# A change to a kernel

A Trainium2 kernel in Tile for eight cores. Each change is traced through the code before it is run; then its result is given, and at the end why.

## The inputs

From the reference program:

~~~python
kernel_name = 'mk_prb_d1_jaxref_r4_e54384'
_drawn_inputs = setup_float32
def setup_float32(seed: int=0):
    np.random.seed(seed)
    _w = jnp.asarray
    def _L0_attn_setup():
        import jax, jax.numpy as jnp
        import numpy as np
        NUM_HEADS = 16
        ROPE_BASE = 10000.0
        def _rotate_half(x):
            xr = x.reshape(*x.shape[:-1], -1, 2)
            x1, x2 = (xr[..., 0], xr[..., 1])
            return jnp.stack((-x2, x1), axis=-1).reshape(x.shape)
        def _rope(x):
            hd = x.shape[-1]
            n = x.shape[-2]
            inv_freq = 1.0 / ROPE_BASE ** (jnp.arange(0, hd, 2, dtype=jnp.float32) / hd)
            freqs = jnp.outer(jnp.arange(n, dtype=jnp.float32), inv_freq)
            freqs = jnp.repeat(freqs, 2, axis=-1)
            return x * jnp.cos(freqs) + _rotate_half(x) * jnp.sin(freqs)
        key = jax.random.key(0)
        k0, k1, k2 = jax.random.split(key, 3)
        B, N, D = (2, 512, 256)
        X = jax.random.normal(k0, (B, N, D), jnp.float32)
        Wqkv = jax.random.normal(k1, (D, 3 * D), jnp.float32) * D ** (-0.5)
        Wout = jax.random.normal(k2, (D, D), jnp.float32) * D ** (-0.5)
        bout = jnp.zeros((D,), jnp.float32)
        return {'X': X, 'Wqkv': Wqkv, 'Wout': Wout, 'bout': bout}
    _L0_attn_in = _L0_attn_setup()
    def _L0_ffn_setup():
        import jax, jax.numpy as jnp
        import numpy as np
        NUM_TRUE = 8
        NUM_NULL = 2
        NUM_EXPERTS = NUM_TRUE + NUM_NULL
        TOP_K = 2
        key = jax.random.key(0)
        k0, k1, k2 = jax.random.split(key, 3)
        B, S, D = (4, 512, 256)
        inputs = jax.random.normal(k0, (B, S, D), dtype=jnp.float32)
        gate_w = jax.random.normal(k1, (NUM_EXPERTS, D), dtype=jnp.float32) * 0.02
        gate_b = jnp.zeros((NUM_EXPERTS,), dtype=jnp.float32)
        expert_w = jax.random.normal(k2, (NUM_TRUE, D, D), dtype=jnp.float32) * 0.02
        expert_b = jnp.zeros((NUM_TRUE, D), dtype=jnp.float32)
        return {'inputs': inputs, 'gate_w': gate_w, 'gate_b': gate_b, 'expert_w': expert_w, 'expert_b': expert_b}
    _L0_ffn_in = _L0_ffn_setup()
    _d = {'L0_attn_X': _L0_attn_in['X'], 'L0_attn_Wqkv': _L0_attn_in['Wqkv'], 'L0_attn_Wout': _L0_attn_in['Wout'], 'L0_attn_bout': _L0_attn_in['bout'], 'L0_ffn_gate_w': _L0_ffn_in['gate_w'], 'L0_ffn_gate_b': _L0_ffn_in['gate_b'], 'L0_ffn_expert_w': _L0_ffn_in['expert_w'], 'L0_ffn_expert_b': _L0_ffn_in['expert_b']}
    _x0 = _d['L0_attn_X']
    _d['L0_attn_X'] = jax.random.normal(jax.random.fold_in(jax.random.key(0), 1), (2, 2048, 256), dtype=_x0.dtype)
    del _x0
    return _d
def setup_float32(seed=0):
    import zlib
    import numpy as np
    out = dict(_drawn_inputs(seed))
    spreads = {'L0_attn_bout': (0.0, 0.1), 'L0_ffn_gate_b': (0.0, 0.1), 'L0_ffn_expert_b': (0.0, 0.1)}
    factors = {}
    for name, (base, spread) in spreads.items():
        noise = np.random.default_rng([zlib.crc32(name.encode()), seed]).standard_normal(out[name].shape)
        drawn = base * np.exp(spread * noise) if base else spread * noise
        out[name] = jnp.asarray(drawn.astype(out[name].dtype))
    for name, factor in factors.items():
        out[name] = (out[name] * factor).astype(out[name].dtype)
    return out
def setup_inputs():
    return {k: jnp.asarray(v).astype(jnp.bfloat16) for k, v in setup_float32(0).items()}
~~~

## The kernel

This version passes the check below. Parts that the changes do not touch are left out, as marked.

~~~python
import contextlib
import numpy as np
import ml_dtypes
import concourse.bass as bass
import concourse.tile as tile
from concourse import mybir
F32 = mybir.dt.float32
BF16 = mybir.dt.bfloat16
ALU = mybir.AluOpType
ACTF = mybir.ActivationFunctionType
AX = mybir.AxisListType
N = 2048
D = 256
GROUPS = [list(range(8))]
PIECES = [(0, 512), (512, 512), (1024, 512), (1536, 384), (1920, 128)]
HEAT = 1150
BIG = float(np.float32(3.0e38).astype(ml_dtypes.bfloat16))
LIMIT = (4.0 * 60.0) ** 2
SUBS = [(0, 0, 256), (0, 256, 256), (1, 512, 512), (2, 1024, 512), (3, 1536, 384), (4, 1920, 128)]
def input_shard_spec():
    return {"L0_attn_X": ("core_a", None, None)}
def _tables():
# ... lines 23 to 26 left out
    rope = np.tile(half, (4, 1)).astype(ml_dtypes.bfloat16)
    i = np.arange(128)
    ident = np.eye(128, dtype=np.float32)
    tri = np.where(i[None, :] >= i[:, None], BIG, 0.0).astype(np.float32)
# ... lines 31 to 70 left out
def kernel(tc: tile.TileContext, ins: dict, outs: list) -> None:
    nc = tc.nc
    ET = mybir.EngineType
# ... lines 74 to 85 left out
    scratch = nc.dram_tensor("c_scratch", [8, 512], BF16)
    st = contextlib.ExitStack()
    with st:
        const = st.enter_context(tc.tile_pool(name="const", bufs=1))
        work = st.enter_context(tc.tile_pool(name="work", bufs=2))
        ppool = st.enter_context(tc.tile_pool(name="ppool", bufs=5))
        ps_s = st.enter_context(tc.psum_pool(name="ps_s", bufs=1))
        ps_o = st.enter_context(tc.psum_pool(name="ps_o", bufs=1))
        ps_m = st.enter_context(tc.psum_pool(name="ps_m", bufs=2))
        st.enter_context(tc.manual_schedule())
        X = const.tile([128, 16, 256], BF16, name="X")
        xv = x_d[0, :, :].rearrange("(n p) d -> p n d", p=128)
        cst = const.tile([128, 650], BF16, name="cst")
        rope = const.tile([128, N], BF16, name="rope")
        wfull = const.tile([128, 2, 3, 4, 64], BF16, name="wfull")
        warm = const.tile([128, 1], F32, name="warm")
        wsrc = const.tile([128, 512], BF16, name="wsrc")
        VA = const.tile([128, 16, 4, 32], BF16, name="VA")
        woutp = const.tile([128, 4, 256], BF16, name="woutp")
        xo = const.tile([128, 4, 256], BF16, name="xo")
        gw = const.tile([10, 256], BF16, name="gw")
        gb = const.tile([128, 10], BF16, name="gb")
        ebias = const.tile([9, 256], BF16, name="ebias")
        ew = const.tile([128, 8, 2, 256], BF16, name="ew")
# ... lines 110 to 125 left out
        osend = [const.tile([128, 2, 512], BF16, name="osend%d" % c) for c in range(3)]
        for c in range(3):
            nc.vector.memset(osend[c][:], 0.0)
        gs = nc.sync.partition_id() % 4
# ... lines 130 to 141 left out
        ident = cst[:, 0:128]
        fold = cst[:, 128:256]
        tri = cst[:, 256:384]
# ... lines 145 to 148 left out
        wps = ps_o.tile([128, 512], F32, name="OT")
        def dummy(n):
            for _ in range(n):
                nc.tensor.matmul(wps[:], lhsT=wsrc[:, 0:128], rhs=wsrc[:], start=True, stop=True)
        dummy(14)
        wqk = const.tile([128, 2, 8, 2, 8, 2], BF16, name="wqk")
        wv = const.tile([128, 2, 64], BF16, name="wv")
        def wslice(s, g):
            return wfull[:, :, s, bass.ds(g, 1), :].squeeze(2)
        def wprep_act(s, g):
            r = wslice(s, g)
            nc.scalar.copy(out=wqk[:, :, 4 * s:4 * s + 4, 0].rearrange("p k h i t -> p k h (i t)"), in_=r.rearrange("p k (h i) -> p k h i", h=4))
            rt = r.rearrange("p k (h i t) -> p k h i t", h=4, t=2)
            nc.scalar.mul(out=wqk[:, :, 4 * s:4 * s + 4, 1, :, 0], in_=rt[:, :, :, :, 1], mul=-1.0)
            nc.scalar.copy(out=wqk[:, :, 4 * s:4 * s + 4, 1, :, 1], in_=rt[:, :, :, :, 0])
        wqk_f = wqk[:].rearrange("p k a b c d -> p k (a b c d)")
        XT = const.tile([128, 2, N], BF16, name="XT")
        QK = const.tile([128, 2, N], BF16, name="QK")
        KT = const.tile([128, N], BF16, name="KT")
        QT = QK[:, 0, :]
        stats = const.tile([128, 16, 6], F32, name="stats")
        mv = const.tile([128, 16, 2], F32, name="mv")
        rstd = const.tile([128, 16], F32, name="rstd")
        nmr = const.tile([128, 16], F32, name="nmr")
        ve = const.tile([128, 16], F32, name="ve")
        mhalf = const.tile([128, 4], F32, name="mhalf")
        nc.vector.memset(mhalf[:], -0.5)
        def rows(i):
            return X[:, i, :]
        def ln_stats(i0, n):
            for i in range(i0, i0 + n):
                nc.vector.bn_stats(out=stats[:, i, :], in_=rows(i))
            for i in range(i0, i0 + n):
                nc.vector.bn_aggr(out=mv[:, i, :], in_=stats[:, i, :])
        def ln_rstd(i0, n):
            nc.vector.tensor_scalar(out=ve[:, i0:i0 + n], in0=mv[:, i0:i0 + n, 1], scalar1=1e-5, scalar2=None, op0=ALU.add)
            nc.gpsimd.tensor_tensor(out=rstd[:, i0:i0 + n], in0=ve[:, i0:i0 + n], in1=mhalf[:, 0:n], op=ALU.pow)
        def ln_dve(i, dst):
            nc.vector.tensor_scalar(out=dst, in0=rows(i), scalar1=mv[:, i, 0:1], scalar2=rstd[:, i:i + 1], op0=ALU.subtract, op1=ALU.mult)
        def ln_pool(i0, n, dst):
            nc.gpsimd.tensor_tensor(out=nmr[:, i0:i0 + n], in0=mv[:, i0:i0 + n, 0], in1=rstd[:, i0:i0 + n], op=ALU.mult)
            nc.gpsimd.tensor_scalar(out=nmr[:, i0:i0 + n], in0=nmr[:, i0:i0 + n], scalar1=-1.0, scalar2=None, op0=ALU.mult)
            for i in range(i0, i0 + n):
                nc.gpsimd.tensor_scalar(out=dst[:, i - i0, :], in0=rows(i), scalar1=rstd[:, i:i + 1], scalar2=nmr[:, i:i + 1], op0=ALU.mult, op1=ALU.add)
        def transposes(src, n):
            tp = ps_m.tile([128, 2, 128 * n], BF16, name="misc")
            for j in range(n):
                for k in range(2):
                    nc.tensor.transpose(tp[:, k, 128 * j:128 * j + 128], src[:, j, 128 * k:128 * k + 128], ident)
            return tp
        def proj(dst, s, t0, tw):
            for k in range(2):
                nc.tensor.matmul(dst, lhsT=wqk_f[:, k, 128 * s:128 * s + 128], rhs=XT[:, k, t0:t0 + tw], start=(k == 0), stop=(k == 1))
        def vproj(n0, n):
            vp = ps_m.tile([128, n, 64], F32, name="misc")
            for j in range(n):
                for k in range(2):
                    nc.tensor.matmul(vp[:, j, :], lhsT=XT[:, k, 128 * (n0 + j):128 * (n0 + j) + 128], rhs=wv[:, k, :], start=(k == 0), stop=(k == 1))
            return vp
        def vcopy(vp, n0, n):
            nc.vector.tensor_copy(out=VA[:, n0:n0 + n, :, 0:16], in_=vp[:].rearrange("p j (h i) -> p j h i", h=4))
        def ropemul(s, ps, t0, tw):
            nc.vector.tensor_tensor(out=QK[:, s, t0:t0 + tw], in0=ps, in1=rope[:, t0:t0 + tw], op=ALU.mult)
        stats_done = [0]
        def stats_gen(n0, xn):
            ln_stats(n0, 2)
            yield 0.95, 0, 1
            ln_stats(n0 + 2, 2)
            ln_rstd(n0, 4)
            ln_pool(n0, 4, xn)
            stats_done[0] += 1
            yield 1.0, 0, 1
        def chunk_gen(t0, xn):
            n0, tw = t0 // 128, 512
            for hf in range(2):
                tp = transposes(xn[:, 2 * hf:2 * hf + 2, :], 2)
                nc.vector.tensor_copy(out=XT[:, :, t0 + 256 * hf:t0 + 256 * hf + 256], in_=tp[:])
                yield 0.35, 0.25, 1
            pk = ps_m.tile([128, tw], F32, name="misc")
            proj(pk[:], 1, t0, tw)
            ropemul(1, pk[:], t0, tw)
            yield 0.6, 0.5, 1
            pf = ps_m.tile([128, tw], F32, name="misc")
            nc.tensor.matmul(pf[:], lhsT=fold, rhs=QK[:, 1, t0:t0 + tw], start=True, stop=True)
            nc.vector.tensor_copy(out=KT[:, t0:t0 + tw], in_=pf[:])
            yield 0.6, 0.25, 1
            pq = ps_m.tile([128, tw], F32, name="misc")
            proj(pq[:], 0, t0, tw)
            ropemul(0, pq[:], t0, tw)
            yield 0.6, 0.5, 1
            vp = vproj(n0, 4)
            vcopy(vp, n0, 4)
            yield 0.35, 0.3, 1
        every = {pi: const.tile([128, 8, PIECES[pi][1]], BF16, name="every%d" % pi) for pi in (3, 4)}
        orecv = [const.tile([128, 8, 128], BF16, name="orecv%d" % c) for c in range(3)]
        y_all = [const.tile([128, 8, 256], BF16, name="y_all%d" % c) for c in range(3)]
        f_last = const.tile([128, 8, 256], BF16, name="f_last")
        f_mine = const.tile([128, 4, 256], BF16, name="f_mine")
        turn = [0]
        def next_stream():
            turn[0] += 1
            return "s%d" % (turn[0] % 3)
        def gather(dst, src):
            with tc.collective(replica_groups=GROUPS, shared_outs=[dst], sems=1, stream=next_stream()) as cc:
                (recv,) = cc.sems
                cc.remote_dma_broadcast_einops(dst, src, remote_sem=recv, repeat="R p f -> S p R f")
                cc.wait_inc(recv, 16, acquire=[dst])
        def exchange(dst, src):
            with tc.collective(replica_groups=GROUPS, shared_outs=[dst], sems=1, stream=next_stream()) as cc:
                (recv,) = cc.sems
                cc.remote_dma_broadcast_einops(dst, src, remote_sem=recv, rearrange="R p S f -> S p R f")
                cc.wait_inc(recv, 16, acquire=[dst])
        def finish_gen(pi, osb):
            q0, qw = PIECES[pi]
            nt = qw // 128
            lt = ps_m.tile([128, nt, 4], F32, name="misc")
            for j in range(nt):
                nc.tensor.matmul(lt[:, j, :], lhsT=osb[:, 128 * j:128 * j + 128], rhs=sel, start=True, stop=True)
            rl = work.tile([128, 4, 4, 1], F32, name="rl")
            nc.vector.reciprocal(out=rl[:, 0:nt, :, 0], in_=lt[:])
            rx = work.tile([128, 4, 4, 32], BF16, name="rx")
            nc.vector.tensor_copy(out=rx[:, 0:nt], in_=rl[:, 0:nt].to_broadcast([128, nt, 4, 32]))
            yield 0.6, 0.2, 1
            rb = ps_m.tile([128, 512], F32, name="misc")
            for j in range(nt):
                nc.tensor.matmul(rb[:, 128 * j:128 * j + 128], lhsT=rx[:, j].rearrange("p h i -> p (h i)"), rhs=ident, start=True, stop=True)
            if pi < 3:
                nc.vector.tensor_tensor(out=osend[pi][:, bass.ds(bdve, 1), :].squeeze(1), in0=osb[:], in1=rb[:], op=ALU.mult)
                exchange(orecv[pi][:], osend[pi][:].rearrange("p b (g f) -> p (b g) f", g=4))
            else:
                otn = work.tile([128, 512], BF16, name="otn")
                nc.vector.tensor_tensor(out=otn[:, 0:qw], in0=osb[:, 0:qw], in1=rb[:, 0:qw], op=ALU.mult)
                gather(every[pi][:], otn[:, 0:qw])
            yield 0.6, 0.2, 1
        def own_gen(c):
            while not f_done[0]:
                yield 0, 0, 1
            w = ps_m.tile([128, 256], F32, name="misc")
            for r in range(8):
                nc.tensor.matmul(w[:], lhsT=orecv[c][:, r, :], rhs=woutp[:, r % 4, :], start=(r == 0), stop=(r == 7))
            y = work.tile([128, 256], BF16, name="y_own")
            nc.vector.tensor_tensor(out=y[:], in0=w[:], in1=f_mine[:, c, :], op=ALU.add)
            gather(y_all[c][:], y[:])
            for b in range(2):
                nc.sync.dma_start(out=out_d[b, 512 * c:512 * c + 512, :].rearrange("(g p) d -> p g d", p=128), in_=y_all[c][:, 4 * b:4 * b + 4, :])
            yield 0.35, 0.9, 1
        def out_tile(pi, j, y, w):
            q0, qw = PIECES[pi]
            jc = (q0 + 128 * j) // 128 % 4
            for b in range(2):
                for gg in range(4):
                    nc.tensor.matmul(w[:, b, :], lhsT=every[pi][:, 4 * b + gg, 128 * j:128 * j + 128], rhs=woutp[:, gg, :], start=(gg == 0), stop=(gg == 3))
            nc.vector.tensor_tensor(out=y[:, j], in0=w, in1=f_last[:, jc:jc + 5:4, :], op=ALU.add)
            nc.sync.dma_start(out=out_d[:, q0 + 128 * j:q0 + 128 * j + 128, :].rearrange("b p d -> p b d"), in_=y[:, j])
        def out_gen(pi):
            nt = PIECES[pi][1] // 128
            y = work.tile([128, nt, 2, 256], BF16, name="y%d" % nt)
            for j in range(nt):
                w = ps_m.tile([128, 2, 256], F32, name="misc")
                out_tile(pi, j, y, w[:])
                yield 0.6, 0.9, 1
        def ffn_gen():
            while stats_done[0] < 2:
                yield 0, 0, 1
            mvo = const.tile([128, 4, 2], F32, name="mvo")
            rso = const.tile([128, 4], F32, name="rso")
            nc.gpsimd.tensor_copy(out=mvo[:], in_=mv[:].rearrange("p (c g) s -> p c g s", g=4)[:, :, bass.ds(gpool, 1), :].squeeze(2))
            nc.gpsimd.tensor_copy(out=rso[:], in_=rstd[:].rearrange("p (c g) -> p c g", g=4)[:, :, bass.ds(gpool, 1)].squeeze(2))
            xnT = const.tile([128, 2, 512], BF16, name="xnT")
            xrT = const.tile([128, 2, 512], BF16, name="xrT")
# ... lines 319 to 321 left out
            gp = ps_m.tile([128, 2, 10], BF16, name="misc")
            for k in range(2):
                nc.tensor.transpose(gp[:, k, :], gw[:, 128 * k:128 * k + 128], ident[0:10, 0:10])
            gwT = const.tile([128, 2, 10], BF16, name="gwT")
            nc.vector.tensor_copy(out=gwT[:], in_=gp[:])
            yield 0.1, 0.1, 1
            lp = ps_m.tile([128, 5, 10], F32, name="misc")
# ... lines 329 to 333 left out
            lraw = const.tile([128, 5, 10], F32, name="lraw")
            nc.vector.tensor_copy(out=lraw[:], in_=lp[:])
            lg = const.tile([128, 4, 10], F32, name="lg")
            lm = const.tile([128, 4, 10], F32, name="lm")
            top = const.tile([128, 4, 8], F32, name="top")
            rep = const.tile([128, 4, 10], F32, name="rep")
            pool = nc.gpsimd
            pool.tensor_tensor(out=lm[:], in0=lraw[:, 4:5, :].to_broadcast([128, 4, 10]), in1=mvo[:, :, 0:1].to_broadcast([128, 4, 10]), op=ALU.mult)
            pool.tensor_tensor(out=lm[:], in0=lraw[:, 0:4, :], in1=lm[:], op=ALU.subtract)
            pool.tensor_tensor(out=lm[:], in0=lm[:], in1=rso[:].unsqueeze(2).to_broadcast([128, 4, 10]), op=ALU.mult)
            pool.tensor_tensor(out=lg[:], in0=lm[:], in1=gb[:].unsqueeze(1).to_broadcast([128, 4, 10]), op=ALU.add)
            yield 0.1, 0.0, 2
            for j in range(4):
                nc.vector.max(out=top[:, j, :], in_=lg[:, j, :])
            pe = const.tile([128, 4, 10], F32, name="pe")
# ... lines 349 to 354 left out
            nc.scalar.activation(out=pe[:], in_=pe[:], func=ACTF.Exp)
            pool.tensor_tensor(out=pe[:], in0=pe[:], in1=rep[:], op=ALU.mult)
            yield 0.5, 0, 2
            den = const.tile([128, 4, 1], F32, name="den")
            dz = const.tile([128, 4, 1], F32, name="dz")
            nc.vector.reduce_sum(out=den[:], in_=pe[:, :, 0:8], axis=AX.X)
            nc.vector.scalar_tensor_tensor(out=dz[:], in0=den[:], scalar=0.0, in1=den[:], op0=ALU.is_equal, op1=ALU.add)
            nc.vector.reciprocal(out=dz[:], in_=dz[:])
            cw = const.tile([128, 4, 8], BF16, name="cw")
            pool.tensor_tensor(out=cw[:], in0=pe[:, :, 0:8], in1=dz[:].to_broadcast([128, 4, 8]), op=ALU.mult)
            cT = const.tile([9, 512], BF16, name="cT")
            pool.memset(cT[:], 1.0)
            yield 0.5, 0, 2
            cp = ps_m.tile([8, 512], BF16, name="misc")
            for j in range(4):
                nc.tensor.transpose(cp[:, 128 * j:128 * j + 128], cw[:, j, :], ident)
            nc.vector.tensor_copy(out=cT[0:8, :], in_=cp[:])
            nc.sync.dma_start(out=scratch[:, :], in_=cT[0:8, :])
            cb = const.tile([128, 8, 512], BF16, name="cb")
            for e in range(0, 8, 4):
                nc.sync.dma_start(out=cb[:, e:e + 4], in_=scratch[e:e + 4, :].partition_broadcast(128))
            yield 0.35, 0.3, 4
            while not done_chunks[0]:
                yield 0, 0, 1
            for k in range(2):
                nc.sync.dma_start(out=xnT[:, k, :].rearrange("p (c t) -> p c t", c=4), in_=XT[:, k, :].rearrange("p (c g t) -> p c g t", c=4, g=4)[:, :, bass.ds(gs, 1), :].squeeze(2))
            yield 0, 0, 3
            xs = const.tile([128, 8, 2, 512], BF16, name="xs")
            def scale(j, e0, eng):
                t = slice(128 * j, 128 * j + 128)
                eng.tensor_tensor(out=xs[:, e0:e0 + 4, :, t], in0=xnT[:, :, t].unsqueeze(1).to_broadcast([128, 4, 2, 128]), in1=cb[:, e0:e0 + 4, t].unsqueeze(2).to_broadcast([128, 4, 2, 128]), op=ALU.mult)
            scale(2, 4, pool)
            scale(3, 4, pool)
            scale(0, 0, nc.vector)
            yield 0.6, 0, 1
            for j in range(4):
                fp = ps_m.tile([128, 256], F32, name="misc")
                nc.tensor.matmul(fp[:], lhsT=cT[:, 128 * j:128 * j + 128], rhs=ebias[:], start=True, stop=False)
                for e in range(8):
                    for k in range(2):
                        nc.tensor.matmul(fp[:], lhsT=xs[:, e, k, 128 * j:128 * j + 128], rhs=ew[:, e, k, :], start=False, stop=(e == 7 and k == 1))
                    if e == 1 and j < 2:
                        scale(j, 4, nc.vector)
                    if e == 5 and j < 3:
                        scale(j + 1, 0, nc.vector)
                    yield 0.6 * (e == 1 and j < 2 or e == 5 and j < 3), 0.27, 0
                nc.vector.tensor_tensor(out=f_mine[:, j, :], in0=fp[:], in1=xo[:, j, :], op=ALU.add)
                yield 0.35, 0.0, 1
            gather(f_last[:], f_mine[:, 3, :])
            f_done[0] = True
            yield 0, 0, 1
        flag = const.tile([1, 1], mybir.dt.int32, name="flag")
        bound = const.tile([128, 4, 2], F32, name="bound")
        def guard_gen():
            def square(c):
                sq = work.tile([128, 2, 512], BF16, name="sq")
                v = QK[:, 0, 512 * c:512 * c + 512]
                nc.gpsimd.tensor_tensor(out=sq[:, 0], in0=v, in1=v, op=ALU.mult)
                v = KT[:, 512 * c:512 * c + 512]
                nc.gpsimd.tensor_tensor(out=sq[:, 1], in0=v, in1=v, op=ALU.mult)
                return sq
            def largest(c, sq):
                np_ = ps_m.tile([128, 4, 2, 4], F32, name="misc")
                for j in range(4):
                    for t in range(2):
                        nc.tensor.matmul(np_[:, j, t, :], lhsT=sq[:, t, 128 * j:128 * j + 128], rhs=own, start=True, stop=True)
                nc.vector.reduce_max(out=bound[:, c, :], in_=np_[:].rearrange("p j t h -> p t j h"), axis=AX.XY)
            sq0 = square(0)
            sq1 = square(1)
            yield 0, 0, 5
            largest(0, sq0)
            yield 0.2, 0.4, 1
            largest(1, sq1)
            yield 0.2, 0.4, 1
            for c in (2, 3):
                while chunks_done[0] < c - 1:
                    yield 0, 0, 1
                sq = square(c)
                yield 0, 0, 3
                largest(c, sq)
                yield 0.2, 0.4, 1
            bm = const.tile([128, 2], BF16, name="bm")
            nc.vector.reduce_max(out=bm[:], in_=bound[:].rearrange("p c t -> p t c"), axis=AX.X)
            bp = ps_m.tile([1, 2, 128], F32, name="misc")
            for t in range(2):
                nc.tensor.matmul(bp[:, t, :], lhsT=bm[:, t:t + 1], rhs=ident, start=True, stop=True)
            b2 = const.tile([1, 2], F32, name="b2")
            nc.vector.reduce_max(out=b2[:], in_=bp[:], axis=AX.X)
            nc.vector.tensor_scalar(out=flag[:], in0=b2[:, 0:1], scalar1=b2[:, 1:2], scalar2=LIMIT, op0=ALU.mult, op1=ALU.is_gt)
            yield 0.5, 0.1, 2
        def true_max_path(g, osbs):
            lowhot = const.tile([128, 2], F32, name="lowhot")
            nc.vector.tensor_copy(out=lowhot[:], in_=cst[:, 648:650])
            for t0 in range(0, N, 512):
                p = ps_m.tile([128, 512], F32, name="misc")
                nc.tensor.matmul(p[:], lhsT=fold16, rhs=QT[:, t0:t0 + 512], start=True, stop=True)
                nc.vector.tensor_copy(out=QT[:, t0:t0 + 512], in_=p[:])
                v = KT[:, t0:t0 + 512]
                nc.vector.tensor_scalar(out=v, in0=v, scalar1=lowhot[:, 0:1], scalar2=lowhot[:, 1:2], op0=ALU.mult, op1=ALU.add)
            rowmask = const.tile([128, 3968], BF16, name="rowmask")
            colmask = const.tile([128, 1920], BF16, name="colmask")
            tq = ps_m.tile([128, 128], F32, name="misc")
            nc.tensor.matmul(tq[:], lhsT=tri, rhs=ident, start=True, stop=True)
            nc.vector.memset(rowmask[:, 0:1920], 0.0)
            nc.vector.tensor_scalar(out=rowmask[:, 1920:2048], in0=tq[:], scalar1=-BIG, scalar2=None, op0=ALU.add)
            nc.vector.memset(rowmask[:, 2048:3968], -BIG)
            nc.vector.memset(colmask[:, 0:384], -BIG)
            nc.vector.tensor_scalar(out=colmask[:, 384:512], in0=tri, scalar1=-BIG, scalar2=None, op0=ALU.add)
            nc.vector.memset(colmask[:, 512:1920], 0.0)
            mrow = const.tile([128, 4, 32], BF16, name="mrow")
            nc.vector.memset(mrow[:], 0.0)
            sm = const.tile([128, 512], F32, name="sm")
            mx = const.tile([128, 4, 4], F32, name="mx")
            m = const.tile([128, 4], F32, name="m")
            ptmp = const.tile([128, 512], BF16, name="ptmp")
            qi = const.tile([128, 128], BF16, name="qi")
            ki = const.tile([128, 128], BF16, name="ki")
            vi = const.tile([128, 4, 32], BF16, name="vi")
            with tc.For_i(0, 16) as i:
                nc.vector.tensor_copy(out=qi[:], in_=QT[:, bass.ds(i * 128, 128)])
                for h in range(4):
                    r = slice(32 * h, 32 * h + 32)
                    for c in range(4):
                        p = ps_m.tile([128, 512], F32, name="misc")
                        nc.tensor.matmul(p[:], lhsT=qi[r, :], rhs=KT[r, 512 * c:512 * c + 512], start=True, stop=True)
                        nc.vector.tensor_tensor(out=sm[:], in0=p[:], in1=rowmask[:, bass.ds(1920 + 512 * c - i * 128, 512)], op=ALU.add)
                        nc.vector.reduce_max(out=mx[:, h, c:c + 1], in_=sm[:], axis=AX.X)
                nc.vector.reduce_max(out=m[:], in_=mx[:], axis=AX.X)
                nc.vector.tensor_scalar(out=mrow[:, :, 16], in0=m[:], scalar1=-1.0, scalar2=None, op0=ALU.mult)
                p = ps_m.tile([128, 128], F32, name="misc")
                nc.tensor.matmul(p[:], lhsT=mrow[:].rearrange("p h i -> p (h i)"), rhs=ident, start=True, stop=True)
                v = QT[:, bass.ds(i * 128, 128)]
                nc.vector.tensor_tensor(out=v, in0=v, in1=p[:], op=ALU.add)
            OT = ps_o.tile([128, 512], F32, name="OT")
            for pi in osbs:
                q0 = PIECES[pi][0]
                nc.tensor.matmul(OT[:], lhsT=wsrc[:, 0:128], rhs=wsrc[:], start=True, stop=False, skip_group_check=True)
                with tc.For_i(0, q0 // 128 + 4) as kb:
                    nc.vector.tensor_copy(out=ki[:], in_=KT[:, bass.ds(kb * 128, 128)])
                    nc.vector.tensor_copy(out=vi[:], in_=VA[:, bass.ds(kb, 1), :, :].squeeze(1))
                    for h in range(4):
                        r = slice(32 * h, 32 * h + 32)
                        p = ps_m.tile([128, 512], F32, name="misc")
                        nc.tensor.matmul(p[:], lhsT=ki[r, :], rhs=QT[r, q0:q0 + 512], start=True, stop=True)
                        nc.vector.tensor_tensor(out=sm[:], in0=p[:], in1=colmask[:, bass.ds(384 + q0 - kb * 128, 512)], op=ALU.add)
                        nc.scalar.activation(out=ptmp[:], in_=sm[:], func=ACTF.Exp, scale=0.25)
                        nc.tensor.matmul(OT[32 * h:32 * h + 32, :], lhsT=vi[:, h, :], rhs=ptmp[:], start=False, stop=False, tile_position=(0, 32 * h), skip_group_check=True)
                nc.tensor.matmul(OT[:], lhsT=wsrc[:, 0:128], rhs=wsrc[:], start=False, stop=True, skip_group_check=True)
                nc.vector.tensor_copy(out=osbs[pi][:], in_=OT[:])
            def scores(dst, bank):
                for (pi, h, kb, a, w, off) in bank:
                    nc.tensor.matmul(dst[:, off:off + w], lhsT=KT[32 * h:32 * h + 32, 128 * kb:128 * kb + 128], rhs=QT[32 * h:32 * h + 32, a:a + w], start=True, stop=True)
            for gi in sorted({t[1] for t in units[cur["pos"]:] if t[1] < g}):
                banks, width = groups[gi]
                for bi, bank in enumerate(banks):
                    p = ps_m.tile([128, 512], F32, name="misc")
                    scores(p, bank)
                    nc.scalar.activation(out=P_t[gi][:, bi, 0:width], in_=p[:, 0:width], func=ACTF.Exp, scale=0.25)
                mask(gi)
            for bi, bank in enumerate(groups[g][0]):
                scores(S_t[g][:, bi, :], bank)
        groups = _plan()
# ... lines 517 to 535 left out
        def fill(g):
            banks, width = groups[g]
            S = ps_s.tile([128, 3 - g % 2, 512], F32, name="S%d" % (g % 2))
            for si in range(max(len(b) for b in banks)):
                for bi, bank in enumerate(banks):
                    if si >= len(bank):
                        continue
                    (pi, h, kb, a, w, off) = bank[si]
                    nc.tensor.matmul(S[:, bi, off:off + w], lhsT=KT[32 * h:32 * h + 32, 128 * kb:128 * kb + 128], rhs=QT[32 * h:32 * h + 32, a:a + w], start=True, stop=True)
            S_t[g] = S
        def expo(g):
            banks, width = groups[g]
            P = ppool.tile([128, 3 - g % 2, 512], BF16, name="P%d" % (g % 2))
            nb = len(banks)
            nc.scalar.activation(out=P[:, 0:nb, 0:width], in_=S_t.pop(g)[:, 0:nb, 0:width], func=ACTF.Exp, scale=0.25)
            P_t[g] = P
        def mask(g):
            banks, width = groups[g]
            P = P_t[g]
            diag = [[off for (pi, h, kb, a, w, off) in bank if a == 128 * kb] for bank in banks]
            bi, nb, cost = 0, len(banks), 0.0
            while bi < nb:
                e = bi + 1
                while e < nb and diag[e] == diag[bi]:
                    e += 1
                for o in diag[bi]:
                    v = P[:, bi:e, o:o + 128]
                    nc.vector.tensor_tensor(out=v, in0=v, in1=tri.unsqueeze(1).to_broadcast([128, e - bi, 128]), op=ALU.min)
                    cost += 0.06 + 0.07 * (e - bi)
                bi = e
            return cost
        cur = {"pi": 0, "OT": None, "pos": 0}
        def pv(g):
            lanes = [[], [], [], []]
            while cur["pos"] < len(units):
                pi, gi, si, bi, u = units[cur["pos"]]
                if row_end[si_row(u)] > g or pi != cur["pi"]:
# ... lines 573 to 576 left out
            for pi, gi, si, bi, u in batch:
                if cur["OT"] is None:
                    cur["OT"] = ps_o.tile([128, 512], F32, name="OT")
                (_, h, kb, a, w, off) = u
                c0 = a - PIECES[pi][0]
                seen = done.get((pi, h), 0)
                nc.tensor.matmul(cur["OT"][32 * h:32 * h + 32, c0:c0 + w], lhsT=VA[:, kb, h, :], rhs=P_t[gi][:, bi, off:off + w], start=(seen == 0), stop=(seen + 1 == total[pi, h]), tile_position=(0, 32 * h), skip_group_check=True)
                done[pi, h] = seen + 1
                left[pi] -= 1
            pi = cur["pi"]
            if pi < len(PIECES) and left[pi] == 0:
                qw = PIECES[pi][1]
                osb = work.tile([128, 512], BF16, name="osb", bufs=3)
# ... lines 590 to 597 left out
        xnA, xnB, xnC, xnD = [work.tile([128, 2, 256], BF16, name="xn" + c) for c in "ABCD"]
        def norm2(i0, xn):
            for j in range(2):
                ln_dve(i0 + j, xn[:, j, :])
        def xt_act(xn, t0):
            tp = transposes(xn, 2)
            nc.scalar.copy(out=XT[:, :, t0:t0 + 256], in_=tp[:])
# ... lines 605 to 612 left out
        SA = ps_s.tile([128, 3, 512], F32, name="S0")
        SQ = ps_s.tile([128, 2, 512], F32, name="S1")
# ... lines 615 to 620 left out
        dummy(2)
        nc.tensor.matmul(SA[:, 1, 0:256], lhsT=fold, rhs=QK[:, 1, 0:256], start=True, stop=True)
        nc.scalar.copy(out=KT[:, 0:256], in_=SA[:, 1, 0:256])
        KB = ps_m.tile([128, 256], F32, name="misc")
        proj(KB[:], 1, 256, 256)
# ... lines 626 to 631 left out
        FB = ps_m.tile([128, 256], F32, name="misc")
        nc.tensor.matmul(FB[:], lhsT=fold, rhs=QK[:, 1, 256:512], start=True, stop=True)
        nc.scalar.copy(out=KT[:, 256:512], in_=FB[:])
        fill(1)
        expo(1)
# ... lines 637 to 641 left out
        def kq(t0):
            for s_ in (1, 0):
                p = ps_m.tile([128, 256], F32, name="misc")
                proj(p[:], s_, t0, 256)
                ropemul(s_, p[:], t0, 256)
        def fold_act(t0):
            p = ps_m.tile([128, 256], F32, name="misc")
            nc.tensor.matmul(p[:], lhsT=fold, rhs=QK[:, 1, t0:t0 + 256], start=True, stop=True)
            nc.scalar.copy(out=KT[:, t0:t0 + 256], in_=p[:])
        kq(512)
        norm2(6, xnD)
# ... lines 653 to 667 left out
        active = []
        done_chunks, f_done = [False], [False]
        def add(gen, slot, wait=0):
            active.append([gen, slot + wait])
        def zip_gen(a, b):
            for r in a:
                yield r
                yield next(b)
            yield from b
        xn2 = work.tile([128, 4, 256], BF16, name="xn2")
        xn3 = work.tile([128, 4, 256], BF16, name="xn3")
        def seq(a, b):
            yield from a
            yield 0, 0, 2
            yield from b
        c2 = seq(stats_gen(8, xn2), chunk_gen(1024, xn2))
        c3 = chunk_gen(1536, xn3)
        ffn = ffn_gen()
        need = {2: c2, 3: c3}
        add(c2, 4)
        add(stats_gen(12, xn3), 6)
        add(c3, 12)
        guard = guard_gen()
        chunks_done, guard_done, chunk_set = [0], [False], set()
        add(guard, 8)
        add(ffn, 13)
        def finished(gen):
            if gen in (c2, c3):
                chunk_set.add(2 if gen is c2 else 3)
                chunks_done[0] = len(chunk_set)
                done_chunks[0] = len(chunk_set) == 2
            if gen is guard:
                guard_done[0] = True
        def force(gen):
            for _ in gen:
                pass
            active[:] = [a for a in active if a[0] is not gen]
            finished(gen)
        def heat(n):
            w = PIECES[cur["pi"]][1]
            while n > 0:
                m = min(n, w)
                nc.tensor.matmul(cur["OT"][:, 0:m], lhsT=wsrc[:, 0:128], rhs=wsrc[:, 0:m], start=False, stop=False, skip_group_check=True)
                n -= m
        cols_of = [sum(u[4] for bank in banks for u in bank) / 4 for banks, w in groups]
        window = [0.0, 0.0]
        G = len(groups)
        pending, checked = {}, False
        dve = pe_t = last_slot = 0.0
        held = False
        for g in range(4, G + 1):
            if not checked and cur["OT"] is None and guard_done[0]:
                checked = True
                unsafe = nc.values_load(flag[:], min_val=0, max_val=1)
                with tc.If(unsafe > 0):
                    true_max_path(g, pending)
                for pi in pending:
                    add(finish_gen(pi, pending[pi]), g + 1 + pi)
                    add(own_gen(pi), g + 8 + pi)
            if g + 1 < G:
                for c in {u[3] // 512 for bank in groups[g + 1][0] for u in bank}:
# ... lines 729 to 736 left out
            last_slot = slot
            f = None
            before = cur["pos"]
            if g >= G - 4 or g % 2 == 0 or held:
                before = cur["pos"]
                f = pv(g - 2 if g < G - 1 else g - 1)
                pe_t += (0.11 + 0.045 * (cur["pos"] - before)) if cur["pos"] > before else 0.0
                held = f is not None
            if f is not None:
                if not checked:
                    pending[f[0]] = f[1]
                elif f[0] < 3:
                    add(finish_gen(*f), g + 4)
                    add(own_gen(f[0]), g + 12)
                else:
                    active.insert(0, [finish_gen(*f), g + 1])
# ... lines 753 to 755 left out
            for item in list(active):
                while item[1] <= g and dve < slot + 0.2 and pe_t < slot + 0.15:
                    try:
                        d, p, wait = next(item[0])
                        dve += d
                        cols += 1900 * p
                        pe_t += p + 0.11 * (p > 0 and not switched)
                        switched = switched or p > 0
                        item[1] = g + wait
# ... lines 765 to 768 left out
            lack = 3 * HEAT - sum(window) - cols
            if lack > 64 and g < G - 1 and cur["OT"] is not None and all(done.get((cur["pi"], h), 0) for h in range(4)):
                n = min(1024, int(lack / 64) * 64)
                heat(n)
# ... lines 773 to 782 left out
~~~

## The check

Each version is built for the chip and then run in the instruction-level simulator with its race detector on. The run must end, and the outputs must be finite and agree with the reference within bounds. A version can fail by a data race, a semaphore race, a deadlock, NaN or inf, wrong values, a read of memory that it has not written, or a refusal by the build. The simulator fills memory that was never written with NaN and refuses most reads of bytes that still belong to an earlier tile. Tile gives a tile its slot at its first write; tiles of one tag take their slots in the order in which the code first writes them, while other ready work may be reordered; a deadlock over slots is found when the kernel is built.

## Change 1, to the kernel above

~~~diff
--- before.py
+++ after.py
@@ -215,9 +215,12 @@
             yield 0.95, 0, 1
             ln_stats(n0 + 2, 2)
             ln_rstd(n0, 4)
-            ln_pool(n0, 4, xn)
+            ln_pool(n0 + 2, 2, xn[:, 2:4, :])
             stats_done[0] += 1
-            yield 1.0, 0, 1
+            yield 1.0, 0, 2
+            for j in range(2):
+                ln_dve(n0 + j, xn[:, j, :])
+            yield 0.5, 0, 1
         def chunk_gen(t0, xn):
             n0, tw = t0 // 128, 512
             for hf in range(2):
@@ -365,6 +368,10 @@
             cT = const.tile([9, 512], BF16, name="cT")
             pool.memset(cT[:], 1.0)
             yield 0.5, 0, 2
+            while not done_chunks[0]:
+                yield 0, 0, 1
+            for k in range(2):
+                nc.sync.dma_start(out=xnT[:, k, :].rearrange("p (c t) -> p c t", c=4), in_=XT[:, k, :].rearrange("p (c g t) -> p c g t", c=4, g=4)[:, :, bass.ds(gs, 1), :].squeeze(2))
             cp = ps_m.tile([8, 512], BF16, name="misc")
             for j in range(4):
                 nc.tensor.transpose(cp[:, 128 * j:128 * j + 128], cw[:, j, :], ident)
@@ -374,11 +381,6 @@
             for e in range(0, 8, 4):
                 nc.sync.dma_start(out=cb[:, e:e + 4], in_=scratch[e:e + 4, :].partition_broadcast(128))
             yield 0.35, 0.3, 4
-            while not done_chunks[0]:
-                yield 0, 0, 1
-            for k in range(2):
-                nc.sync.dma_start(out=xnT[:, k, :].rearrange("p (c t) -> p c t", c=4), in_=XT[:, k, :].rearrange("p (c g t) -> p c g t", c=4, g=4)[:, :, bass.ds(gs, 1), :].squeeze(2))
-            yield 0, 0, 3
             xs = const.tile([128, 8, 2, 512], BF16, name="xs")
             def scale(j, e0, eng):
                 t = slice(128 * j, 128 * j + 128)
@@ -406,33 +408,19 @@
         flag = const.tile([1, 1], mybir.dt.int32, name="flag")
         bound = const.tile([128, 4, 2], F32, name="bound")
         def guard_gen():
-            def square(c):
+            for c in range(4):
+                while c > 1 and chunks_done[0] < c - 1:
+                    yield 0, 0, 1
                 sq = work.tile([128, 2, 512], BF16, name="sq")
-                v = QK[:, 0, 512 * c:512 * c + 512]
-                nc.gpsimd.tensor_tensor(out=sq[:, 0], in0=v, in1=v, op=ALU.mult)
-                v = KT[:, 512 * c:512 * c + 512]
-                nc.gpsimd.tensor_tensor(out=sq[:, 1], in0=v, in1=v, op=ALU.mult)
-                return sq
-            def largest(c, sq):
+                for t, v in ((0, QK[:, 0, 512 * c:512 * c + 512]), (1, KT[:, 512 * c:512 * c + 512])):
+                    nc.vector.tensor_tensor(out=sq[:, t], in0=v, in1=v, op=ALU.mult)
+                    yield 0.37, 0, 1
                 np_ = ps_m.tile([128, 4, 2, 4], F32, name="misc")
                 for j in range(4):
                     for t in range(2):
                         nc.tensor.matmul(np_[:, j, t, :], lhsT=sq[:, t, 128 * j:128 * j + 128], rhs=own, start=True, stop=True)
                 nc.vector.reduce_max(out=bound[:, c, :], in_=np_[:].rearrange("p j t h -> p t j h"), axis=AX.XY)
-            sq0 = square(0)
-            sq1 = square(1)
-            yield 0, 0, 5
-            largest(0, sq0)
-            yield 0.2, 0.4, 1
-            largest(1, sq1)
-            yield 0.2, 0.4, 1
-            for c in (2, 3):
-                while chunks_done[0] < c - 1:
-                    yield 0, 0, 1
-                sq = square(c)
-                yield 0, 0, 3
-                largest(c, sq)
-                yield 0.2, 0.4, 1
+                yield 0.2, 0.25, 1
             bm = const.tile([128, 2], BF16, name="bm")
             nc.vector.reduce_max(out=bm[:], in_=bound[:].rearrange("p c t -> p t c"), axis=AX.X)
             bp = ps_m.tile([1, 2, 128], F32, name="misc")
@@ -441,26 +429,28 @@
             b2 = const.tile([1, 2], F32, name="b2")
             nc.vector.reduce_max(out=b2[:], in_=bp[:], axis=AX.X)
             nc.vector.tensor_scalar(out=flag[:], in0=b2[:, 0:1], scalar1=b2[:, 1:2], scalar2=LIMIT, op0=ALU.mult, op1=ALU.is_gt)
+            guard_done[0] = True
             yield 0.5, 0.1, 2
         def true_max_path(g, osbs):
+            one = ps_m.tile([128, 512], F32, name="misc")
             lowhot = const.tile([128, 2], F32, name="lowhot")
             nc.vector.tensor_copy(out=lowhot[:], in_=cst[:, 648:650])
             for t0 in range(0, N, 512):
-                p = ps_m.tile([128, 512], F32, name="misc")
+                p = one
                 nc.tensor.matmul(p[:], lhsT=fold16, rhs=QT[:, t0:t0 + 512], start=True, stop=True)
                 nc.vector.tensor_copy(out=QT[:, t0:t0 + 512], in_=p[:])
                 v = KT[:, t0:t0 + 512]
                 nc.vector.tensor_scalar(out=v, in0=v, scalar1=lowhot[:, 0:1], scalar2=lowhot[:, 1:2], op0=ALU.mult, op1=ALU.add)
             rowmask = const.tile([128, 3968], BF16, name="rowmask")
-            colmask = const.tile([128, 1920], BF16, name="colmask")
-            tq = ps_m.tile([128, 128], F32, name="misc")
-            nc.tensor.matmul(tq[:], lhsT=tri, rhs=ident, start=True, stop=True)
+            colmask = const.tile([128, 2432], BF16, name="colmask")
+            tq = one[:, 0:128]
+            nc.tensor.matmul(tq, lhsT=tri, rhs=ident, start=True, stop=True)
             nc.vector.memset(rowmask[:, 0:1920], 0.0)
-            nc.vector.tensor_scalar(out=rowmask[:, 1920:2048], in0=tq[:], scalar1=-BIG, scalar2=None, op0=ALU.add)
+            nc.vector.tensor_scalar(out=rowmask[:, 1920:2048], in0=tq, scalar1=-BIG, scalar2=None, op0=ALU.add)
             nc.vector.memset(rowmask[:, 2048:3968], -BIG)
             nc.vector.memset(colmask[:, 0:384], -BIG)
             nc.vector.tensor_scalar(out=colmask[:, 384:512], in0=tri, scalar1=-BIG, scalar2=None, op0=ALU.add)
-            nc.vector.memset(colmask[:, 512:1920], 0.0)
+            nc.vector.memset(colmask[:, 512:2432], 0.0)
             mrow = const.tile([128, 4, 32], BF16, name="mrow")
             nc.vector.memset(mrow[:], 0.0)
             sm = const.tile([128, 512], F32, name="sm")
@@ -475,16 +465,16 @@
                 for h in range(4):
                     r = slice(32 * h, 32 * h + 32)
                     for c in range(4):
-                        p = ps_m.tile([128, 512], F32, name="misc")
+                        p = one
                         nc.tensor.matmul(p[:], lhsT=qi[r, :], rhs=KT[r, 512 * c:512 * c + 512], start=True, stop=True)
                         nc.vector.tensor_tensor(out=sm[:], in0=p[:], in1=rowmask[:, bass.ds(1920 + 512 * c - i * 128, 512)], op=ALU.add)
                         nc.vector.reduce_max(out=mx[:, h, c:c + 1], in_=sm[:], axis=AX.X)
                 nc.vector.reduce_max(out=m[:], in_=mx[:], axis=AX.X)
                 nc.vector.tensor_scalar(out=mrow[:, :, 16], in0=m[:], scalar1=-1.0, scalar2=None, op0=ALU.mult)
-                p = ps_m.tile([128, 128], F32, name="misc")
-                nc.tensor.matmul(p[:], lhsT=mrow[:].rearrange("p h i -> p (h i)"), rhs=ident, start=True, stop=True)
+                p = one[:, 0:128]
+                nc.tensor.matmul(p, lhsT=mrow[:].rearrange("p h i -> p (h i)"), rhs=ident, start=True, stop=True)
                 v = QT[:, bass.ds(i * 128, 128)]
-                nc.vector.tensor_tensor(out=v, in0=v, in1=p[:], op=ALU.add)
+                nc.vector.tensor_tensor(out=v, in0=v, in1=p, op=ALU.add)
             OT = ps_o.tile([128, 512], F32, name="OT")
             for pi in osbs:
                 q0 = PIECES[pi][0]
@@ -494,7 +484,7 @@
                     nc.vector.tensor_copy(out=vi[:], in_=VA[:, bass.ds(kb, 1), :, :].squeeze(1))
                     for h in range(4):
                         r = slice(32 * h, 32 * h + 32)
-                        p = ps_m.tile([128, 512], F32, name="misc")
+                        p = one
                         nc.tensor.matmul(p[:], lhsT=ki[r, :], rhs=QT[r, q0:q0 + 512], start=True, stop=True)
                         nc.vector.tensor_tensor(out=sm[:], in0=p[:], in1=colmask[:, bass.ds(384 + q0 - kb * 128, 512)], op=ALU.add)
                         nc.scalar.activation(out=ptmp[:], in_=sm[:], func=ACTF.Exp, scale=0.25)
@@ -507,7 +497,7 @@
             for gi in sorted({t[1] for t in units[cur["pos"]:] if t[1] < g}):
                 banks, width = groups[gi]
                 for bi, bank in enumerate(banks):
-                    p = ps_m.tile([128, 512], F32, name="misc")
+                    p = one
                     scores(p, bank)
                     nc.scalar.activation(out=P_t[gi][:, bi, 0:width], in_=p[:, 0:width], func=ACTF.Exp, scale=0.25)
                 mask(gi)
@@ -678,7 +668,7 @@
         xn3 = work.tile([128, 4, 256], BF16, name="xn3")
         def seq(a, b):
             yield from a
-            yield 0, 0, 2
+            yield 0, 0, 1
             yield from b
         c2 = seq(stats_gen(8, xn2), chunk_gen(1024, xn2))
         c3 = chunk_gen(1536, xn3)
@@ -689,15 +679,13 @@
         add(c3, 12)
         guard = guard_gen()
         chunks_done, guard_done, chunk_set = [0], [False], set()
-        add(guard, 8)
-        add(ffn, 13)
+        add(guard, 14)
+        add(ffn, 10)
         def finished(gen):
             if gen in (c2, c3):
                 chunk_set.add(2 if gen is c2 else 3)
                 chunks_done[0] = len(chunk_set)
                 done_chunks[0] = len(chunk_set) == 2
-            if gen is guard:
-                guard_done[0] = True
         def force(gen):
             for _ in gen:
                 pass
~~~

### Trace

1. The hunks in order.
 - `stats_gen`: GpSimd now normalizes rows n0+2 and n0+3 into `xn[:, 2:4, :]`. After a two-slot wait, VectorE writes `xn[:, 0:2]`.
 - `ffn_gen`: the `done_chunks` wait and the two `xnT` DMAs move in front of `cp`. One `yield 0, 0, 3` goes.
 - `guard_gen`: the squares move from GpSimd to VectorE, in one loop over c = 0..3 with tag `sq`. `guard_done` is set inside the generator.
 - `true_max_path`: one `misc` PSUM tile `one` replaces many. `colmask` grows from 1920 to 2432 columns.
 - Scheduling: `seq` waits one slot less, the guard starts at 14 (was 8) and ffn at 10 (was 13). `finished` no longer sets `guard_done`.

2. Does `ln_pool(n0 + 2, 2, xn[:, 2:4, :])` index correctly? For n0 = 8, i0 = 10, so i = 10 and 11 write `dst[:, 0]` and `dst[:, 1]`, which are `xn[:, 2]` and `xn[:, 3]`. `nmr[:, 10:12]` is written by the two preceding GpSimd instructions. `mv` and `rstd` come from `ln_stats` and `ln_rstd(n0, 4)`, which cover 8..11. `ln_dve(8, xn[:, 0, :])` and `ln_dve(9, xn[:, 1, :])` fill the other two rows with the same (x - mean) * rstd. All operands are in SBUF, legal for both engines, and Tile orders VectorE behind the `pow` on GpSimd. Coverage is complete for n0 = 8 and n0 = 12.

3. Can a transpose be written into the program before the late `ln_dve` pair? For c2, `seq` exhausts `stats_gen(8, xn2)` before `chunk_gen(1024, xn2)`, so no. For xn3 the two are separate entries: `add(stats_gen(12, xn3), 6)` and `add(c3, 12)`. Nominal trips: g = 6 does the first two statistics, g = 7 the second half (item becomes 9), g = 9 the `ln_dve` pair, g = 10 ends.
 c3's first transposes read `xn[:, 0:2, :]` at 12. The order breaks only if the second half slips to g = 11 or 12, because then the entry sleeps past 12 while c3 is ready. If it is merely late and still ready, it stands ahead of c3 in `active` and emits `ln_dve` first.

4. How likely is that slip? The Exp of a group covers up to 1536 or 1024 elements per lane, so by the ScalarE cost on the Trainium skill's activation page a slot is roughly 1.0 to 1.5 us. Declared VectorE work is about 0.95 at g = 4, 1.0 at 5, 0.95 at 6, then c2's 0.5 with the other 1.0 at 7, plus masks of a few tenths. A slip of one or two slots is conceivable; a slip of four is not supported by these numbers. The slot formula is partly left out. `force(c3)` could also run it early, when a group touches columns at 1536 or above, so the piece positions are needed.

5. Piece positions. Columns per head: piece 0 has 512+384+256+128 = 1280; piece 1, 2048+1280 = 3328; piece 2, 4096+1280 = 5376; piece 3, 12*384+768 = 5376; piece 4, 2048. Times four heads over 512 gives 10, 26, 42, 42 and 16 banks. At 2.5 banks per group the ends fall near groups 4, 14, 31, 48 and 54, if `_plan` goes piece by piece; it is left out. Chunk 3 is then first needed near 31, so no early force arises, and step 3's order holds on this arithmetic.

6. Does the guard finish in time? It starts at 14 and takes two squares and one reduction per chunk, each with wait 1: c = 0 occupies 14 to 16, c = 1 17 to 19, c = 2 20 to 22, c = 3 23 to 25, and the flag comes at 26. c = 2 waits for `chunks_done` of 1, c = 3 for 2; c3 starts at 12 and has about six steps, so both hold by 20. The guard stands before ffn in the list.
 The test needs `cur["OT"] is None`, true at piece boundaries: the one after piece 1 (near 16) is missed, the one after piece 2 (near 33) follows 26 by several slots. `pending` then holds 0, 1 and 2, exactly the three `osb` buffers. Had piece 3 joined, a fourth `osb` would wait on readers not yet written and `own_gen(3)` would index past `orecv`. The margin is about seven slots.

7. Is `guard_done` set too early? The assignment follows the `tensor_scalar` that writes `flag`, so `values_load(flag[:])` comes later in program order and Tile supplies the wait. The generator's one remaining step does nothing.

8. Are the guard's squares sound? `sq[:, 0]` and `sq[:, 1]` are both written before the matmuls read them, although a yield falls between. Two buffers serve four chunks, each released by its matmuls. `np_` is taken after the yields, so no PSUM tile is held while the generator sleeps. VectorE takes the bf16 SBUF inputs from partition 0, with no quadrant mismatch. `QK` and `KT` for chunks 0 and 1 are produced before or early in the loop.

9. ffn's earlier start: it idles until `stats_done` reaches 2, counted after `ln_rstd`, so `mv` and `rstd` for all 16 rows exist; the late `ln_dve` pair writes neither. The moved wait is satisfied by c2 and c3, which do not depend on ffn, so no circular wait forms. `xnT`'s DMAs follow every `XT` writer, and `scale` follows by a tracked dependency, so the dropped yield cost only time. `cT` is set to ones before `cT[0:8]` is overwritten, as needed.

10. `misc` slots. ffn now reaches its `fp` loop near 25, and `fp` stays open over yields, so the guard's `np_` and `bp` can run beside it. Two buffers leave one for the others, each of which is read out at once by an instruction written right beside it. At g near 33 the If may also meet an open `fp`; `one` then needs just the second slot. The matmuls into `one` are in a different bank, so `fp`'s written bits survive, by the Trainium skill's PSUM page: a first matmul clears only its own bank.

11. `one` inside the path: each user is a matmul with `start=True`, then a VectorE or ScalarE read, then the next matmul, ordered as write-after-read on one tile. `tq` and the `p` that is `one[:, 0:128]` are access patterns and are passed without `[:]`. Slices `p[:, 0:width]` and `dst[:, off:off + w]` still fit 512 columns.

12. `colmask`: index 384+q0-128*kb; for q0 = 1024, kb = 0 reads 1408..1920, for kb = 11 0..512. All of 0..2432 is written by two memsets and the diagonal block. Growth is 1024 bytes per partition; the total cannot be formed with lines left out.

13. Weighing: no certain fault was found. The riskiest new access is c3's transpose of `xn3[:, 0:2]` after the postponed `ln_dve`; it is closed by `add(stats_gen(12, xn3), 6)` against `add(c3, 12)`, with about three slots to spare. A slip would make the transpose take data not yet written. Next comes the guard missing the boundary after piece 2, which would let piece 3 join `pending`, with the faults named in step 6. The forecast is a pass.

Verdict before the run: it passes the check (chance of passing: 77 in 100).

### Result

The version passed the check.

## Why change 1 passed

A near version deadlocked:

~~~text
concourse.bass_interp.DeadlockException: Deadlock detected!
Tile misc_1111 (needed by I-1108, BassTileConditionalBlock from kernel.py::709) is waiting for a slot of tag 'misc' (without tag= or offset=, a tile's tag is its name) of pool 'ps_m' (bufs=2); only 1 of that tag's slots is held (by misc_1060), but this control-flow block can't start until as many are free as its body uses.
If the tiles on a line above must be live at the same time, raise bufs= for their tag or give some of them another tag.
Core 0, ins I-1380, InstMatmult from kernel.py::533 deadlocked waiting for instruction I-1114, InstTensorScalarPtr from kernel.py::442 to complete in instruction I-1380
[cut]
~~~

From that version to this one (the hunks that bear on the fault; 4 others are left out):

~~~diff
--- before.py
+++ after.py
@@ -484,5 +485,5 @@
                     for h in range(4):
                         r = slice(32 * h, 32 * h + 32)
-                        p = ps_m.tile([128, 512], F32, name="misc")
+                        p = one
                         nc.tensor.matmul(p[:], lhsT=ki[r, :], rhs=QT[r, q0:q0 + 512], start=True, stop=True)
                         nc.vector.tensor_tensor(out=sm[:], in0=p[:], in1=colmask[:, bass.ds(384 + q0 - kb * 128, 512)], op=ALU.add)
@@ -497,5 +498,5 @@
                 banks, width = groups[gi]
                 for bi, bank in enumerate(banks):
-                    p = ps_m.tile([128, 512], F32, name="misc")
+                    p = one
                     scores(p, bank)
                     nc.scalar.activation(out=P_t[gi][:, bi, 0:width], in_=p[:, 0:width], func=ACTF.Exp, scale=0.25)
~~~

The easiest place to break was the number of `misc` slots `true_max_path` needs inside `tc.If(unsafe > 0)`. `ps_m` has two. `ffn_gen` takes `fp` and keeps it over many yields, while `add(guard, 14)` and `add(ffn, 10)` let the block be written while `fp` is open.

The line that keeps it right is `one = ps_m.tile([128, 512], F32, name="misc")`, with every former `misc` tile in the path now `one` or a slice of it. The body then uses one slot, and one is free.

The near version took a new `misc` tile at the two uses printed, and likely at the others, whose hunks are left out. Its message gives the rule: a control-flow block cannot start until as many slots are free as its body uses. With one of the two slots held it could not start, so its body used more than one. One was held by `misc_1060`, likely `fp` (the message does not name its code). TensorE's I-1380, likely the matmul in `fill`, waits for I-1114, likely the path's `tensor_scalar` that rewrites `KT`. If `fp`'s later matmuls stand behind I-1380 in TensorE order, its slot is never released.

The passing kernel before the change also used fresh tiles. There, with `add(guard, 8)` and `add(ffn, 13)`, the block was likely written while no `fp` was open; the slot formula and `_plan` are left out, so the lines shown do not settle it. Reuse of `one` is safe because Tile orders each matmul after the previous read of that tile.

On a chip. No chip run of this version is shown, and a pass in the simulator leaves that open.

The trace in hindsight. The forecast was right. Step 10 decided it: "`one` then needs just the second slot" is the real protection, though the rule that the whole block waits for all its slots is not stated there.

Step 3 is false in "only if the second half slips to g = 11 or 12". A later slip also breaks the order, since the entry then sleeps two slots while c3 is ready, and so does an early `force(c3)`, which step 4 itself adds.

Steps 4 to 6 and the slot numbers of step 10 are estimates resting on `_plan`, the slot formula and parts of `ffn_gen`, all left out. The pass settles that this schedule wrote `xn3[:, 0:2]` in time, that the guard met a usable boundary, and that the larger `colmask` fits. The second fault feared, a fourth `osb`, is not in the passing version.

To carry over. When a change moves a conditional block to where another generator may hold a PSUM tile across yields, count the slots of that tag which the block's whole body uses against those still free at its start.
